# A change to a kernel

A Trainium2 kernel in Tile for eight cores. Each change is traced through the code before it is run; then its result is given, and at the end why.

## The inputs

From the reference program:

~~~python
kernel_name = 'mk_adaln_d1_jaxref_r8_e18a4b'
~~~

The reference program's inputs, by name, type and shape, before any split over the cores:

~~~text
L0_attn_x: bfloat16 [2, 1024, 256]
L0_attn_Wq: bfloat16 [256, 256]
L0_attn_Wk: bfloat16 [256, 256]
L0_attn_Wv: bfloat16 [256, 256]
L0_attn_Wg1: bfloat16 [256, 16]
L0_attn_Wg2: bfloat16 [16, 256]
L0_attn_bg2: bfloat16 [256]
L0_attn_Wgate: bfloat16 [256, 256]
L0_attn_norm_w: bfloat16 [16]
L0_attn_Wo: bfloat16 [256, 256]
L0_ffn_gate_w: bfloat16 [8, 256]
L0_ffn_expert_fc1: bfloat16 [8, 176, 256]
L0_ffn_expert_fc2: bfloat16 [8, 176, 256]
L0_ffn_expert_proj: bfloat16 [8, 256, 176]
L0_ffn_shared_fc1: bfloat16 [704, 256]
L0_ffn_shared_fc2: bfloat16 [704, 256]
L0_ffn_shared_proj: bfloat16 [256, 704]
L0_ffn_shared_gate_w: bfloat16 [1, 256]
L0_c: bfloat16 [2, 256]
L0_wmod: bfloat16 [256, 1536]
~~~

## The kernel

This version passes the check below. Parts that the changes do not touch are left out, as marked.

~~~python
import numpy as np
from concourse import bass, mybir
AF = mybir.ActivationFunctionType
ALU = mybir.AluOpType
AX = mybir.AxisListType
BF = mybir.dt.bfloat16
F32 = mybir.dt.float32
GROUPS = [list(range(8))]
EPS = 1e-5
C_ID = 0
C_U = 128
C_X0 = 256
C_X1 = 264
C_SU = 272
C_S1 = 400
C_BK = 528
C_RP = 656
C_CM = 784
C_ME = 848
C_N = 850
def _tables():
    p = np.arange(128)
# ... lines 23 to 42 left out
def input_shard_spec():
    e = ("core_a", "core_b", "hbm")
    return {
        "L0_attn_x": ("core_a", ("core_b", "hbm"), None),
        "L0_c": ("core_a", None),
        "L0_ffn_expert_fc1": (e, None, None),
        "L0_ffn_expert_fc2": (e, None, None),
        "L0_ffn_expert_proj": (e, None, None),
    }
def kernel(tc, ins, outs):
# ... lines 53 to 57 left out
    V, S, T, G = nc.vector, nc.scalar, nc.tensor, nc.gpsimd
    ET = mybir.EngineType
    with tc.sbuf_pool(name="sb", bufs=1) as sb, tc.psum_pool(name="ps", bufs=6) as pp, \
            tc.psum_pool(name="pso", bufs=1) as po, tc.sbuf_pool(name="wk", bufs=4) as wk, \
            tc.tile_pool(name="dram", bufs=1, space=bass.MemoryType.DRAM) as dp, \
            tc.manual_schedule(engines={ET.PE, ET.Activation, ET.DVE, ET.Pool, ET.SP}):
        def ps(shape, name, dt=F32):
            return pp.tile(shape, dt, name=name, tag="ps")
        def sbt(shape, name, dt=BF):
            return sb.tile(shape, dt, name=name)
        mine = [sbt([128, 768], f"mine{i}") for i in range(2)]
        W = [sbt([128, 8, 768], f"W{i}") for i in range(2)]
        st = sbt([128, 66], "st", F32)
        ST = sbt([128, 8, 66], "ST", F32)
        yt = [sbt([128, 256], "y0"), sbt([128, 128], "y1a"), sbt([128, 128], "y1b")]
        YT = [sbt([128, 8, 256], f"Y{t}") for t in range(2)]
        with tc.collective(replica_groups=GROUPS, shared_outs=[W[0][:], W[1][:], ST[:], YT[0][:], YT[1][:]], sems=6) as cc:
            D = nc.sync
# ... lines 76 to 82 left out
            def wload(key, name, eng=D):
                t = sbt([128, 2, 256], name)
                eng.dma_start(out=t[:], in_=ins[key].rearrange("(k p) n -> p k n", p=128))
                return t
# ... lines 87 to 109 left out
            nw = sbt([16, 1], "nw")
            D.dma_start(out=nw[:], in_=ins["L0_attn_norm_w"][:].unsqueeze(1))
            D.dma_start(out=fB[0:48, 0, :], in_=e1[128:176, :])
            D.dma_start(out=fB[0:48, 1, :], in_=e2[128:176, :])
# ... lines 114 to 124 left out
            G.dma_start(out=pAB[:, :, 176:256], in_=ins["L0_ffn_shared_proj"][:, bass.ds(pid * 80, 80)].rearrange("(k p) f -> p k f", p=128))
            fH = sbt([64, 2, 256], "fH")
            G.dma_start(out=fH[:, 0, :], in_=ins["L0_ffn_shared_fc1"][640:704, :])
            G.dma_start(out=fH[:, 1, :], in_=ins["L0_ffn_shared_fc2"][640:704, :])
            pH = sbt([128, 2, 64], "pH")
            G.dma_start(out=pH[:], in_=ins["L0_ffn_shared_proj"][:, 640:704].rearrange("(k p) f -> p k f", p=128))
            idn = ct[:, C_ID:C_ID + 128]
            dm = sbt([128, 512], "dm")
            V.memset(dm[:], 0.0)
# ... lines 134 to 137 left out
            nrow = sbt([1, 128], "nrow")
            V.memset(nrow[:], -1.0)
            onf = sbt([128, 128], "onf", F32)
            V.memset(onf[:], 1.0 / 256.0)
            Tq = sbt([128, 6, 66], "Tq", F32)
            V.memset(Tq[:], 0.0)
            Vz = sbt([128, 2, 2, 256], "Vz")
            G.memset(Vz[:], 0.0)
            gbase = G.snap((pid // 4) * 4)
            gquart = G.snap(pid % 4)
            gquart1 = G.snap(pid % 4 + 1)
            gquart2 = G.snap(pid % 4 + 2)
            PD = po.tile([128, 512], F32, name="PD", tag="O0")
            def dummy(n, N=512, to=None):
                to = ps([128, 512], "PE") if to is None else to
                for _ in range(n):
                    T.matmul(to[:, 0:N], dm[:, 0:128], dm[:, 0:N], start=True, stop=True)
            dummy(8, to=PD)
            bs = sbt([128, 2, 6], "bs", F32)
            mv = sbt([128, 2, 2], "mv", F32)
# ... lines 158 to 166 left out
            S.activation(rs1[:], ln1[:], AF.Exp, scale=-0.5)
            V.tensor_scalar(out=ce[:], in0=ce[:], scalar1=1.0, scalar2=None, op0=ALU.add)
            V.reciprocal(out=ce[:], in_=ce[:])
            sT = sbt([128, 2], "sT")
            V.tensor_tensor(out=sT[:], in0=ce[:], in1=cT[:], op=ALU.mult)
            xn = sbt([128, 2, 256], "xn")
            for t in range(2):
                V.tensor_scalar(out=xn[:, t, :], in0=x[:, t, :], scalar1=mv[:, t, 0:1], scalar2=rs1[:, t:t + 1], op0=ALU.subtract, op1=ALU.mult)
            me = sbt([128, 2], "me", F32)
            G.tensor_copy(out=me[:], in_=ct[:, C_ME:C_ME + 2])
            sTb = sbt([128, 2, 128], "sTb")
            G.tensor_copy(out=sTb[:], in_=sT[:].unsqueeze(2).to_broadcast([128, 2, 128]))
            idf = sbt([128, 128], "idf", F32)
            G.tensor_copy(out=idf[:], in_=idn)
            def modcol(b0, name):
                m = ps([128, 4], "pm")
                for j in range(4):
                    for k in range(2):
                        T.matmul(m[:, j:j + 1], wm[:, k, b0 + 128 * j:b0 + 128 * j + 128], sT[:, k:k + 1], start=(k == 0), stop=(k == 1))
                o = sbt([128, 4], name, F32)
                V.tensor_copy(out=o[:, 0:2], in_=m[:, 0:2])
                V.tensor_scalar(out=o[:, 2:4], in0=m[:, 2:4], scalar1=1.0, scalar2=None, op0=ALU.add)
                return o
# ... lines 190 to 226 left out
            def ga_mm(i):
                gm = ps([128, 256], f"gm{i}")
                b0 = (512, 1280)[i]
                for k in range(2):
                    T.matmul(gm[:], sTb[:, k, :], wm[:, k, b0:b0 + 256], start=(k == 0), stop=(k == 1))
                return gm
            def ga_abs(i, gm):
                S.activation(ga_a[:, i, :], gm[:], AF.Abs, scale=2.0)
            def ga_mul(i, gm):
                V.tensor_scalar(out=ga_s[:, i, :], in0=gm[:], scalar1=0.0, scalar2=0.5, op0=ALU.is_ge, op1=ALU.subtract)
                V.scalar_tensor_tensor(out=gax[:, i, :], in0=ga_a[:, i, :], scalar=0.5, in1=ga_s[:, i, :], op0=ALU.max, op1=ALU.mult)
            kt = ps([128, 2, 256], "kt")
            for t in range(2):
# ... lines 240 to 245 left out
            kT = po.tile([128, 2, 256], F32, name="kT", tag="O0")
# ... lines 247 to 249 left out
            qT = po.tile([128, 2, 256], F32, name="qT", tag="O1")
            for m in range(2):
                for k in range(2):
                    T.matmul(qT[:, m, :], wq[:, k, m * 128:m * 128 + 128], hT[:, k, :], start=(k == 0), stop=(k == 1))
            tA = ps([128, 768], "tA", BF)
            for i in range(2):
                for k in range(2):
                    T.transpose(tA[:, (2 * i + k) * 128:(2 * i + k) * 128 + 128], fA[:, i, k * 128:k * 128 + 128], idn)
            for k in range(2):
                T.transpose(tA[:, 512 + 128 * k:640 + 128 * k], pAB[:, k, 0:128], idn)
            gm0 = ga_mm(0)
            for t in range(2):
                V.tensor_tensor(out=sp[:, t, :], in0=uu[:, t, :], in1=nz[t][:], op=ALU.max)
            V.tensor_copy(out=mine[0][:], in_=tA[:])
            vt = sbt([128, 2, 256], "vt")
            S.copy(out=vt[:], in_=vp[:])
            ga_abs(0, gm0)
            V.tensor_scalar(out=ga_s[:, 0, :], in0=gm0[:], scalar1=0.0, scalar2=0.5, op0=ALU.is_ge, op1=ALU.subtract)
            for e in range(2):
                G.tensor_copy(out=Vz[:, e].rearrange("p t (h e v) -> p (t h) e v", e=2, v=16)[:, :, e, :],
                              in_=vt[:].rearrange("p t (h e v) -> p (t h) e v", e=2, v=16)[:, :, e, :])
            H = ps([128, 2, 256], "H")
            T.matmul(H[:, 0, :], ct[:, C_SU:C_SU + 128], sp[:, 0, :], start=True, stop=False)
            T.matmul(H[:, 0, :], ct[:, C_S1:C_S1 + 128], sp[:, 1, :], start=False, stop=True)
            T.matmul(H[:, 1, :], ct[:, C_SU:C_SU + 128], sp[:, 1, :], start=True, stop=True)
            Mp = ps([128, 68], "Mp")
            for k in range(2):
                for t in range(2):
                    T.matmul(Mp[:, 64 + k:65 + k], sp[:, t, k * 128:k * 128 + 128], ct[:, C_S1:C_S1 + 1], start=(t == 0), stop=(t == 1))
            T.matmul(Mp[:, 66:67], ct[0:16, C_RP:C_RP + 128], nw[:], start=True, stop=True)
            gt = [ps([128, 264], f"gt{k}") for k in range(2)]
            for k in range(2):
                for t in range(2):
                    T.matmul(gt[k][:, t * 128:t * 128 + 128], sp[:, t, k * 128:k * 128 + 128], ct[:, C_U:C_U + 128], start=True, stop=True)
                for t in range(2):
                    cx = C_X0 if t == 0 else C_X1
# ... lines 286 to 301 left out
            V.tensor_copy(out=nwf[:], in_=Mp[:, 66:67])
            dummy(2)
            for k in range(2):
                for t in range(2):
                    for r in range(4):
                        c0 = k * 128 + 32 * r
                        T.matmul(Mp[32 * r:32 * r + 32, 32 * k:32 * k + 32], Ke[:, t, c0:c0 + 32], vt[:, t, c0:c0 + 32], start=(t == 0), stop=(t == 1))
            eG = sbt([128, 2, 264], "eG", F32)
            Kh = sbt([128, 2, 256], "Kh")
            Qh = sbt([128, 2, 256], "Qh")
            for k in range(2):
                V.tensor_tensor(out=Kh[:, k, :], in0=kT[:, k, :], in1=eN[:, k, :], op=ALU.mult)
            V.tensor_tensor(out=st[:, 0:64].rearrange("p (k e v) -> p k e v", k=2, e=2), in0=Mp[:, 0:64].rearrange("p (k e v) -> p k e v", k=2, e=2),
                            in1=me[:].unsqueeze(1).unsqueeze(3).to_broadcast([128, 2, 2, 16]), op=ALU.mult)
            incS = cc.remote_dma_broadcast_einops(ST[:], st[:], remote_sem=cc.sems[1], repeat="R p f -> S p R f")
            incA = cc.remote_dma_broadcast_einops(W[0][:], mine[0][:], remote_sem=cc.sems[0], repeat="R p f -> S p R f")
            for k in range(2):
                S.activation(eG[:, k, :], gt[k][:], AF.Exp)
            for k in range(2):
                V.tensor_tensor(out=Qh[:, k, :], in0=qT[:, k, :], in1=eG[:, k, 0:256], op=ALU.mult)
            kp = ps([128, 2, 256], "kp", BF)
            for k in range(2):
                for t in range(2):
                    T.transpose(kp[:, t, k * 128:k * 128 + 128], Kh[:, k, t * 128:t * 128 + 128], idn)
            gl = sbt([128, 2, 256], "gl")
            ge = sbt([128, 2, 256], "ge", F32)
            gb_ = sbt([128, 2, 256], "gb_")
            S.activation(ge[:], gp[:], AF.Relu, bias=c40[:])
            S.activation(gl[:], gp[:], AF.Copy, scale=nwf[:])
            Kt = sbt([128, 2, 256], "Kt")
            S.copy(out=Kt[:], in_=kp[:])
            dummy(3)
            Qe = sbt([128, 2, 2, 256], "Qe")
            V.tensor_scalar(out=Qe[:, 0], in0=Qh[:], scalar1=me[:, 0:1], scalar2=None, op0=ALU.mult)
            V.tensor_scalar(out=Qe[:, 1], in0=Qh[:], scalar1=me[:, 1:2], scalar2=None, op0=ALU.mult)
            fc = sbt([128, 6, 2, 2], "fc", F32)
            meb = me[:].unsqueeze(1).unsqueeze(1)
            for n0, c in ((0, 0), (3, 1), (5, 2)):
                G.tensor_tensor(out=fc[:, n0:n0 + 1], in0=eG[:, :, 256 + c:257 + c].rearrange("p k c -> p c k").unsqueeze(3).to_broadcast([128, 1, 2, 2]),
                                in1=meb.to_broadcast([128, 1, 2, 2]), op=ALU.mult)
            for n, p, c in ((1, 0, 1), (4, 3, 2), (2, 1, 2)):
                G.tensor_tensor(out=fc[:, n:n + 1], in0=fc[:, p:p + 1], in1=eG[:, :, 256 + c:257 + c].rearrange("p k c -> p c k").unsqueeze(3).to_broadcast([128, 1, 2, 2]), op=ALU.mult)
            KV = [po.tile([128, 2, 2, 32], F32, name=f"KV{cp}", tag=f"O{cp}") for cp in range(2)]
            for t in range(2):
                for k in range(2):
                    for cp in range(2):
                        if t + cp == 2:
                            continue
                        P = slice(64 * cp, 64 * cp + 64)
                        for r in range(4):
                            c0 = k * 128 + 32 * r
                            T.matmul(KV[cp][32 * r:32 * r + 32, t, k, :], Kt[P, t, c0:c0 + 32], vt[P, t, c0:c0 + 32], start=True, stop=True)
            Sr = sbt([128, 6, 2, 32], "Sr")
            for j in range(3):
                kv = KV[j % 2][:, j // 2].rearrange("p k (e v) -> p (k e) v", v=16)
                n0, m = (0, 3, 5)[j], 3 - j
                V.tensor_tensor(out=Sr[:, n0:n0 + m].rearrange("p c k (e v) -> p c (k e) v", v=16), in0=kv.unsqueeze(1).to_broadcast([128, m, 4, 16]),
                                in1=fc[:, n0:n0 + m].rearrange("p c k e -> p c (k e)").unsqueeze(3).to_broadcast([128, m, 4, 16]), op=ALU.mult)
            AT = [ps([128, 2, 2, 2, 64], f"AT{r}") for r in range(4)]
            for t in range(2):
                for cp in range(2):
                    c0 = 128 * t + 64 * cp
                    for k in range(2):
                        for r in range(4):
                            T.matmul(AT[r][64 * cp:64 * cp + 64, t, k, :, :], Kh[32 * r:32 * r + 32, k, c0:c0 + 64],
                                     Qe[32 * r:32 * r + 32, :, k, c0:c0 + 64], start=True, stop=True)
            Qg = sbt([128, 2, 256], "Qg")
            for k in range(2):
                G.tensor_tensor(out=Qg[:, k, :].rearrange("p (c t l) -> p c t l", t=2, c=2), in0=Qh[:, k, :].rearrange("p (t c l) -> p c t l", t=2, c=2),
                                in1=eG[:, k, 260:264].rearrange("p (t c) -> p c t", t=2).unsqueeze(3).to_broadcast([128, 2, 2, 64]), op=ALU.mult)
            cm = ct[:, C_CM:C_CM + 64]
            Am = sbt([128, 4, 8, 64], "Am")
            Ae = sbt([128, 2, 8, 64], "Ae")
            cmb = cm.unsqueeze(1).to_broadcast([128, 8, 64])
            S.activation(ge[:], ge[:], AF.Exp, scale=-1.0, bias=c40[:])
            tB = ps([128, 768], "tB", BF)
            for i in range(2):
                for k in range(2):
                    T.transpose(tB[:, (2 * i + k) * 128:(2 * i + k) * 128 + 128], fB[:, i, k * 128:k * 128 + 128], idn)
            for k in range(2):
                T.transpose(tB[:, 512 + 128 * k:640 + 128 * k], pAB[:, k, 128:256], idn)
            for r in (2, 3):
                S.copy(out=Ae[:, r - 2], in_=AT[r][:].rearrange("p t k e l -> p (t k e) l"))
            for r in (0, 1):
                V.tensor_tensor(out=Am[:, r], in0=AT[r][:].rearrange("p t k e l -> p (t k e) l"), in1=cmb, op=ALU.mult)
            for r in (2, 3):
                V.tensor_tensor(out=Am[:, r], in0=Ae[:, r - 2], in1=cmb, op=ALU.mult)
            S.copy(out=mine[1][:], in_=tB[:])
            incB = cc.remote_dma_broadcast_einops(W[1][:], mine[1][:], remote_sem=cc.sems[2], repeat="R p f -> S p R f")
            S.activation(ge[:], ge[:], AF.Ln, bias=1.0)
            S.activation(gb_[:], ge[:], AF.Exp, scale=-1.0)
            gwp = ps([128, 2, 16], "gwp", BF)
            for k in range(2):
                T.transpose(gwp[:, k, 0:9], gw[:, k * 128:k * 128 + 128], idn[0:9, 0:9])
            m2 = modcol(768, "m2")
            gwT = sbt([128, 2, 9], "gwT", F32)
            V.tensor_copy(out=gwT[:], in_=gwp[:, :, 0:9])
            gwm = sbt([128, 2, 9], "gwm", F32)
            V.tensor_tensor(out=gwm[:], in0=gwT[:], in1=m2[:, 2:4].unsqueeze(2).to_broadcast([128, 2, 9]), op=ALU.mult)
            gm1 = ga_mm(1)
            ga_abs(1, gm1)
            dummy(2)
            cc.wait_inc(cc.sems[1], incS, acquire=[ST[:]])
            S0b = sbt([128, 3, 2, 32], "S0b")
            G.tensor_copy(out=Tq[:, 3:6, :], in_=ST[:, bass.ds(gbase, 3), :])
            G.tensor_copy(out=S0b[:, 2].rearrange("p k f -> p (k f)").unsqueeze(1), in_=Tq[:, bass.ds(gquart2, 1), 0:64])
            d2 = sbt([128, 3, 2], "d2", F32)
            G.tensor_copy(out=d2[:, 0:2, :], in_=Tq[:, bass.ds(gquart1, 2), 64:66])
            G.tensor_tensor(out=S0b[:, 1].unsqueeze(1), in0=Tq[:, bass.ds(gquart1, 1), 0:64].rearrange("p o (k f) -> p o k f", k=2),
                            in1=d2[:, 1:2, :].unsqueeze(3).to_broadcast([128, 1, 2, 32]), op=ALU.mult)
            G.tensor_tensor(out=d2[:, 2, :], in0=d2[:, 0, :], in1=d2[:, 1, :], op=ALU.mult)
            G.tensor_tensor(out=S0b[:, 0].unsqueeze(1), in0=Tq[:, bass.ds(gquart, 1), 0:64].rearrange("p o (k f) -> p o k f", k=2),
                            in1=d2[:, 2:3, :].unsqueeze(3).to_broadcast([128, 1, 2, 32]), op=ALU.mult)
            O = [po.tile([128, 2, 128], F32, name=f"O{t}", tag=f"O{t}") for t in range(2)]
            def av(r, last=False):
                for t in range(2):
                    for k in range(2):
                        for e in range(2):
                            for cp in range(2):
                                P = slice(64 * cp, 64 * cp + 64)
                                T.matmul(O[cp][32 * r:32 * r + 32, k, 64 * t:64 * t + 64], Vz[P, e, t, k * 128 + 32 * r:k * 128 + 32 * r + 32],
                                         Am[P, r, t * 4 + k * 2 + e, :], start=False, stop=(r == 3 and t == 1 and k == 1 and e == 1))
            def s0_mm(i):
                for t in range(2):
                    for k in range(2):
                        for r in range(4):
                            R = slice(32 * r, 32 * r + 32)
                            T.matmul(O[t][R, k, :], S0b[R, i, k, :], Qg[R, k, t * 128:t * 128 + 128], start=(i == 2 and k == 0), stop=(i == 0 and k == 1 and r < 3))
            s0_mm(2)
            for n, c in ((0, 1), (1, 2), (2, 3), (3, 2), (4, 3), (5, 3)):
                t, cp = c // 2, c % 2
                for k in range(2):
                    for r in range(4):
                        R = slice(32 * r, 32 * r + 32)
                        T.matmul(O[cp][R, k, 64 * t:64 * t + 64], Sr[R, n, k, :], Qh[R, k, 128 * t + 64 * cp:128 * t + 64 * cp + 64], start=False, stop=False)
            av(0)
            dummy(1)
            av(1)
            s0_mm(1)
            av(2)
            s0_mm(0)
            av(3)
            dummy(2)
            V.scalar_tensor_tensor(out=gax[:, 0, :], in0=ga_a[:, 0, :], scalar=0.5, in1=ga_s[:, 0, :], op0=ALU.max, op1=ALU.mult)
            gs = sbt([128, 2, 256], "gs")
            V.tensor_tensor(out=gs[:], in0=gl[:], in1=gb_[:], op=ALU.mult)
            sq = sbt([128, 2, 2, 128], "sq")
            rr = sbt([128, 2, 2, 128], "rr", F32)
            rb = sbt([128, 2, 2, 128], "rb")
            og0 = sbt([128, 2, 2, 128], "og0")
            og = sbt([128, 2, 2, 128], "og")
            x1 = sbt([128, 2, 256], "x1", F32)
            xb = sbt([128, 2, 256], "xb")
            h2 = sbt([128, 2, 256], "h2")
            x1T = sbt([128, 2, 2, 128], "x1T", F32)
            mv2 = sbt([128, 2, 2], "mv2", F32)
            rs2 = sbt([128, 2], "rs2", F32)
            gwc = sbt([128, 2, 9], "gwc", F32)
            krow = sbt([128, 9], "krow", F32)
            for t in range(2):
                S.activation(sq[:, t], O[t][:], AF.Square)
            wog = sbt([128, 2, 256], "wog")
            G.tensor_tensor(out=wog[:], in0=wo[:], in1=gax[:, 0:1, :].to_broadcast([128, 2, 256]), op=ALU.mult)
            for t in range(2):
                V.tensor_tensor(out=og0[:, t].rearrange("p k (u l) -> p k u l", u=2), in0=O[t][:].rearrange("p k (u l) -> p k u l", u=2),
                                in1=gs[:].rearrange("p k (u c l) -> p c k u l", u=2, c=2)[:, t], op=ALU.mult)
            ga_mul(1, gm1)
            ssl = []
            for t in range(2):
                ss = ps([128, 2, 128], "ss")
                ssl.append(ss)
                for k in range(2):
                    T.matmul(ss[:, k, :], ct[:, C_BK:C_BK + 128], sq[:, t, k, :], start=True, stop=True)
            for t in range(2):
                S.activation(rr[:, t], ssl[t][:], AF.Ln, bias=eps[:])
                S.activation(rb[:, t], rr[:, t], AF.Exp, scale=-0.5)
            dummy(2)
            gc = ps([128, 2, 16], "gc")
            for k in range(2):
                T.matmul(gc[:, 0, 0:9], onf[:], gwm[:, k, :], start=(k == 0), stop=(k == 1))
            for k in range(2):
                T.matmul(gc[:, 1, 0:9], m2[:, k:k + 1].to_broadcast([128, 128]), gwT[:, k, :], start=(k == 0), stop=(k == 1))
            Atl = []
            for t in range(2):
                V.tensor_tensor(out=og[:, t], in0=og0[:, t], in1=rb[:, t], op=ALU.mult)
                At = ps([128, 256], "At")
                Atl.append(At)
                for k in range(2):
                    T.matmul(At[:], og[:, t, k, :], wog[:, k, :], start=(k == 0), stop=(k == 1))
                if t == 0:
                    V.tensor_tensor(out=x1[:, 0, :], in0=At[:], in1=xr[:, 0, :], op=ALU.add)
            wH = sbt([128, 256], "wH")
            wHp = sbt([64, 256], "wHp")
            tHH = ps([128, 2, 256], "tHH", BF)
            tH = tHH[:, 0, :].rearrange("p (a f) -> p a f", f=64)
            for i in range(2):
                for k in range(2):
                    T.transpose(tH[:, 2 * i + k, :], fH[:, i, k * 128:k * 128 + 128], idn[0:64, 0:64])
            for k in range(2):
                T.transpose(tHH[0:64, 1, 128 * k:128 * k + 128], pH[:, k, :], idn)
            b2 = sbt([128, 2, 6], "b2", F32)
            def rstd2(t):
                V.bn_aggr(out=mv2[:, t, :], in_=b2[:, t, :])
                S.activation(rs2[:, t:t + 1], mv2[:, t, 1:2], AF.Ln, bias=eps[:])
                S.activation(rs2[:, t:t + 1], rs2[:, t:t + 1], AF.Exp, scale=-0.5)
            def router_T(t):
                hf = ps([128, 2, 128], "hf")
                for k in range(2):
                    T.transpose(hf[:, k, :], x1[:, t, k * 128:k * 128 + 128], idf[:])
                return hf
            V.bn_stats(out=b2[:, 0, :], in_=x1[:, 0, :])
            V.tensor_tensor(out=x1[:, 1, :], in0=Atl[1][:], in1=xr[:, 1, :], op=ALU.add)
            rstd2(0)
            V.tensor_tensor(out=gwc[:], in0=gwm[:], in1=gc[:, 0:1, 0:9].to_broadcast([128, 2, 9]), op=ALU.subtract)
            V.tensor_copy(out=krow[:], in_=gc[:, 1, 0:9])
            V.bn_stats(out=b2[:, 1, :], in_=x1[:, 1, :])
            hfs = [router_T(t) for t in range(2)]
            dummy(3)
            rstd2(1)
            V.tensor_scalar(out=xb[:, 0, :], in0=x1[:, 0, :], scalar1=mv2[:, 0, 0:1], scalar2=rs2[:, 0:1], op0=ALU.subtract, op1=ALU.mult)
            S.preload_act_table_set("silu_and_others")
            V.tensor_copy(out=x1T[:, 0], in_=hfs[0][:])
            S.copy(out=x1T[:, 1], in_=hfs[1][:])
            cc.wait_inc(cc.sems[0], incA, acquire=[W[0][:]])
            for r0 in (0, 4):
                G.tensor_tensor(out=W[0][:, r0:r0 + 4, 512:768], in0=W[0][:, r0:r0 + 4, 512:768],
                                in1=gax[:, 1:2, :].to_broadcast([128, 4, 256]), op=ALU.mult)
            cc.wait_inc(cc.sems[2], incB, acquire=[W[1][:]])
            for r0 in (0, 4):
                G.tensor_tensor(out=W[1][:, r0:r0 + 4, 512:768], in0=W[1][:, r0:r0 + 4, 512:768],
                                in1=gax[:, 1:2, :].to_broadcast([128, 4, 256]), op=ALU.mult)
            def post3(t):
                V.tensor_scalar(out=xb[:, t, :], in0=x1[:, t, :], scalar1=mv2[:, t, 0:1], scalar2=rs2[:, t:t + 1], op0=ALU.subtract, op1=ALU.mult)
            def post4(t):
                hp = ps([128, 2, 128], "hp", BF)
                for k in range(2):
                    T.transpose(hp[:, k, :], xb[:, t, k * 128:k * 128 + 128], idn)
                for k in range(2):
                    V.tensor_scalar(out=h2[:, k, t * 128:t * 128 + 128], in0=hp[:, k, :], scalar1=m2[:, 2 + k:3 + k], scalar2=m2[:, k:k + 1], op0=ALU.mult, op1=ALU.add)
            lg = []
            def router_mm():
                l = ps([128, 2, 16], "lg")
                lg.append(l)
                for t in range(2):
                    for k in range(2):
                        T.matmul(l[:, t, 0:9], x1T[:, t, k, :], gwc[:, k, :], start=(k == 0), stop=(k == 1))
            combT = sbt([9, 2, 128], "combT")
            def w2(n, name, dt=F32):
                return sbt([128, 2, n], name, dt)
            l9, m8, dd, th, tsg, den, ex, sm, mk = (w2(n, nm) for n, nm in ((9, "l9"), (8, "m8"), (8, "dd"), (8, "th"), (1, "tsg"), (8, "den"), (8, "ex"), (1, "sm"), (8, "mk")))
            cb = w2(9, "cb", BF)
            def router_a():
                V.tensor_tensor(out=l9[:], in0=lg[0][:, :, 0:9], in1=rs2[:].unsqueeze(2).to_broadcast([128, 2, 9]), op=ALU.mult)
                V.tensor_tensor(out=l9[:], in0=l9[:], in1=krow[:].unsqueeze(1).to_broadcast([128, 2, 9]), op=ALU.add)
                for t in range(2):
                    V.max(out=m8[:, t, :], in_=l9[:, t, 0:8])
                V.tensor_tensor(out=dd[:], in0=l9[:, :, 0:8], in1=m8[:, :, 0:1].to_broadcast([128, 2, 8]), op=ALU.subtract)
                S.activation(th[:], dd[:], AF.Tanh, scale=0.5)
                S.activation(tsg[:], l9[:, :, 8:9], AF.Tanh, scale=0.5)
            def router_b():
                V.tensor_scalar(out=den[:], in0=th[:], scalar1=-1.0, scalar2=1.0, op0=ALU.mult, op1=ALU.add)
                V.reciprocal(out=den[:], in_=den[:])
                V.scalar_tensor_tensor(out=ex[:], in0=th[:], scalar=1.0, in1=den[:], op0=ALU.add, op1=ALU.mult)
                V.tensor_reduce(out=sm[:], in_=ex[:], op=ALU.add, axis=AX.X)
                V.reciprocal(out=sm[:], in_=sm[:])
                V.tensor_tensor(out=mk[:], in0=l9[:, :, 0:8], in1=m8[:, :, 1:2].to_broadcast([128, 2, 8]), op=ALU.is_ge)
                V.tensor_tensor(out=mk[:], in0=mk[:], in1=ex[:], op=ALU.mult)
                V.tensor_tensor(out=cb[:, :, 0:8], in0=mk[:], in1=sm[:].to_broadcast([128, 2, 8]), op=ALU.mult)
                V.tensor_scalar(out=cb[:, :, 8:9], in0=tsg[:], scalar1=0.5, scalar2=0.5, op0=ALU.mult, op1=ALU.add)
            def router_c():
                ctp = ps([9, 2, 128], "ctp", BF)
                for t in range(2):
                    T.transpose(ctp[:, t, :], cb[:, t, :], idn)
                V.tensor_copy(out=combT[:], in_=ctp[:])
            MO = {}
            GR = [(0, 0), (0, 4), (1, 0), (1, 4)]
            def up(t, g, us):
                w, r0 = GR[g]
                hh = [ps([128, 4, 128], f"h{i}") for i in range(2)]
                for i in range(2):
                    for j in range(4):
                        for k in range(2):
                            T.matmul(hh[i][:, j, :], W[w][:, r0 + j, (2 * i + k) * 128:(2 * i + k) * 128 + 128], h2[:, k, t * 128:t * 128 + 128],
                                     start=(k == 0), stop=(k == 1))
                s = wk.tile([128, 4, 128], BF, name="s", tag="s")
                S.activation(s[:], hh[0][:], AF.Silu)
                us.append((s, hh[1]))
            def u_mul(t, g, us):
                s, h = us[g]
                u = sbt([128, 4, 128], f"u{t}{g}")
                V.tensor_tensor(out=u[:], in0=s[:], in1=h[:], op=ALU.mult)
                us[g] = u
            def uph(t, us):
                h1 = ps([64, 2, 128], "h1h")
                for i in range(2):
                    for k in range(2):
                        T.matmul(h1[:, i, :], wH[:, (2 * i + k) * 64:(2 * i + k) * 64 + 64], h2[:, k, t * 128:t * 128 + 128], start=(k == 0), stop=(k == 1))
                s = wk.tile([64, 128], BF, name="sh", tag="sh")
                S.activation(s[:], h1[:, 0, :], AF.Silu)
                u = sbt([64, 128], f"uh{t}")
                V.tensor_tensor(out=u[:], in0=s[:], in1=h1[:, 1, :], op=ALU.mult)
                us.append(u)
            CB = [sbt([128, 8, 2, 128], f"CB{w}") for w in range(2)]
            CBH = sbt([64, 2, 128], "CBH")
            cbd = dp.tile([9, 256], BF, name="cbd")
            def comb_load():
                D.dma_start(out=cbd[:, :], in_=combT[:].rearrange("e t l -> e (t l)"))
                D.dma_start(out=CB[0][:].rearrange("p r t l -> p r (t l)"), in_=cbd[0:8, :].unsqueeze(0).to_broadcast([128, 8, 256]))
                D.dma_start(out=CB[1][0:48].rearrange("p r t l -> p r (t l)"), in_=cbd[0:8, :].unsqueeze(0).to_broadcast([48, 8, 256]))
                D.dma_start(out=CB[1][48:128].rearrange("p r t l -> p r (t l)"), in_=cbd[8:9, :].unsqueeze(0).to_broadcast([80, 8, 256]))
                D.dma_start(out=CBH[:].rearrange("p t l -> p (t l)"), in_=cbd[8:9, :].to_broadcast([64, 256]))
            def comb(t, g, us):
                w, r0 = GR[g]
                V.tensor_tensor(out=us[g][:], in0=us[g][:], in1=CB[w][:, r0:r0 + 4, t, :], op=ALU.mult)
            def combh(t, us):
                V.tensor_tensor(out=us[4][:], in0=us[4][:], in1=CBH[:, t, :], op=ALU.mult)
            def down(t, g, us, first=False, last=False, cols=slice(0, 256)):
                if first and t not in MO:
                    MO[t] = po.tile([128, 256], F32, name=f"MO{t}", tag=f"O{t}")
                d = slice(512 + cols.start, 512 + cols.stop)
                if g == 4:
                    T.matmul(MO[t][:, cols], us[4][:], wHp[:, cols], start=first, stop=last)
                    return
                w, r0 = GR[g]
                for j in range(4):
                    T.matmul(MO[t][:, cols], us[g][:, j, :], W[w][:, r0 + j, d], start=(first and j == 0), stop=(last and j == 3))
            od = out.rearrange("b t c -> (b t) c").rearrange("(r t u l) c -> t u l r c", t=2, u=2, l=64)
            def store(u, cols):
                for t, eng in ((0, nc.sync), (1, S)):
                    eng.dma_start(out=od[t, u, :, :, cols], in_=YT[u][64 * t:64 * t + 64, :, cols])
            incY = [0, 0]
            def fin(i, t, cols):
                y = yt[i]
                V.tensor_tensor(out=y[:], in0=MO[t][:, cols], in1=x1[:, t, cols], op=ALU.add)
                incY[t] += 0
                iy = cc.remote_dma_broadcast_einops(YT[t][:, :, cols], y[:], remote_sem=cc.sems[3 + i], repeat="R p f -> S p R f")
                return iy
            u0, u1 = [], []
            A = slice(0, 256)
            post4(0)
            post3(1)
            up(0, 0, u0)
            post4(1)
            router_mm()
            up(0, 1, u0)
            router_a()
            u_mul(0, 0, u0)
            S.copy(out=wH[:], in_=tHH[:, 0, :])
            V.tensor_tensor(out=wHp[:], in0=tHH[0:64, 1, :], in1=gax[0:64, 1, :], op=ALU.mult)
            up(0, 2, u0)
            router_b()
            u_mul(0, 1, u0)
            up(0, 3, u0)
            u_mul(0, 2, u0)
            router_c()
            comb_load()
            uph(0, u0)
            u_mul(0, 3, u0)
            up(1, 0, u1)
            u_mul(1, 0, u1)
            up(1, 1, u1)
            u_mul(1, 1, u1)
            up(1, 2, u1)
            u_mul(1, 2, u1)
            up(1, 3, u1)
            comb(0, 0, u0)
            u_mul(1, 3, u1)
            comb(0, 1, u0)
            uph(1, u1)
            comb(0, 2, u0)
            comb(0, 3, u0)
            combh(0, u0)
            down(0, 0, u0, first=True)
            down(0, 1, u0)
            down(0, 2, u0)
            down(0, 3, u0)
            down(0, 4, u0, last=True)
            comb(1, 0, u1)
            comb(1, 1, u1)
# ... lines 681 to 683 left out
            combh(1, u1)
            cc.wait_inc(cc.sems[3], i0, acquire=[YT[0][:]])
            store(0, slice(0, 256))
            ii = []
# ... lines 688 to 692 left out
            for i in range(2):
                cc.wait_inc(cc.sems[4 + i], ii[i], acquire=[YT[1][:]])
            store(1, slice(0, 256))
~~~

## The check

Each version is built for the chip and then run in the instruction-level simulator with its race detector on. The run must end, and the outputs must be finite and agree with the reference within bounds. A version can fail by a data race, a semaphore race, a deadlock, NaN or inf, wrong values, a read of memory that it has not written, or a refusal by the build. The simulator fills memory that was never written with NaN and refuses most reads of bytes that still belong to an earlier tile. Tile gives a tile its slot at its first write; tiles of one tag take their slots in the order in which the code first writes them, while other ready work may be reordered; a deadlock over slots is found when the kernel is built.

## Change 1, to the kernel above

~~~diff
--- before.py
+++ after.py
@@ -141,8 +141,8 @@
             V.memset(onf[:], 1.0 / 256.0)
             Tq = sbt([128, 6, 66], "Tq", F32)
             V.memset(Tq[:], 0.0)
-            Vz = sbt([128, 2, 2, 256], "Vz")
-            G.memset(Vz[:], 0.0)
+            V2 = sbt([128, 4, 256], "V2")
+            G.memset(V2[:], 0.0)
             gbase = G.snap((pid // 4) * 4)
             gquart = G.snap(pid % 4)
             gquart1 = G.snap(pid % 4 + 1)
@@ -265,9 +265,15 @@
             S.copy(out=vt[:], in_=vp[:])
             ga_abs(0, gm0)
             V.tensor_scalar(out=ga_s[:, 0, :], in0=gm0[:], scalar1=0.0, scalar2=0.5, op0=ALU.is_ge, op1=ALU.subtract)
+            Vd = sbt([128, 2, 256], "Vd")
             for e in range(2):
-                G.tensor_copy(out=Vz[:, e].rearrange("p t (h e v) -> p (t h) e v", e=2, v=16)[:, :, e, :],
-                              in_=vt[:].rearrange("p t (h e v) -> p (t h) e v", e=2, v=16)[:, :, e, :])
+                D.dma_start(out=Vd[64 * e:64 * e + 64], in_=vt[64 - 64 * e:128 - 64 * e])
+            def v2(src, x):
+                for e in range(2):
+                    P = slice(64 * e, 64 * e + 64)
+                    G.tensor_copy(out=V2[P].rearrange("p (t c) (h e v) -> p c t h e v", c=2, e=2, v=16)[:, e ^ x, :, :, e, :],
+                                  in_=src[P].rearrange("p t (h e v) -> p t h e v", e=2, v=16)[:, :, :, e, :])
+            v2(vt, 0)
             H = ps([128, 2, 256], "H")
             T.matmul(H[:, 0, :], ct[:, C_SU:C_SU + 128], sp[:, 0, :], start=True, stop=False)
             T.matmul(H[:, 0, :], ct[:, C_S1:C_S1 + 128], sp[:, 1, :], start=False, stop=True)
@@ -311,6 +317,9 @@
             Qh = sbt([128, 2, 256], "Qh")
             for k in range(2):
                 V.tensor_tensor(out=Kh[:, k, :], in0=kT[:, k, :], in1=eN[:, k, :], op=ALU.mult)
+            Kz = sbt([128, 2, 2, 256], "Kz")
+            for e in range(2):
+                V.tensor_scalar(out=Kz[:, e], in0=Kh[:], scalar1=me[:, e:e + 1], scalar2=None, op0=ALU.mult)
             V.tensor_tensor(out=st[:, 0:64].rearrange("p (k e v) -> p k e v", k=2, e=2), in0=Mp[:, 0:64].rearrange("p (k e v) -> p k e v", k=2, e=2),
                             in1=me[:].unsqueeze(1).unsqueeze(3).to_broadcast([128, 2, 2, 16]), op=ALU.mult)
             incS = cc.remote_dma_broadcast_einops(ST[:], st[:], remote_sem=cc.sems[1], repeat="R p f -> S p R f")
@@ -330,10 +339,7 @@
             S.activation(gl[:], gp[:], AF.Copy, scale=nwf[:])
             Kt = sbt([128, 2, 256], "Kt")
             S.copy(out=Kt[:], in_=kp[:])
-            dummy(3)
-            Qe = sbt([128, 2, 2, 256], "Qe")
-            V.tensor_scalar(out=Qe[:, 0], in0=Qh[:], scalar1=me[:, 0:1], scalar2=None, op0=ALU.mult)
-            V.tensor_scalar(out=Qe[:, 1], in0=Qh[:], scalar1=me[:, 1:2], scalar2=None, op0=ALU.mult)
+            v2(Vd, 1)
             fc = sbt([128, 6, 2, 2], "fc", F32)
             meb = me[:].unsqueeze(1).unsqueeze(1)
             for n0, c in ((0, 0), (3, 1), (5, 2)):
@@ -357,14 +363,12 @@
                 n0, m = (0, 3, 5)[j], 3 - j
                 V.tensor_tensor(out=Sr[:, n0:n0 + m].rearrange("p c k (e v) -> p c (k e) v", v=16), in0=kv.unsqueeze(1).to_broadcast([128, m, 4, 16]),
                                 in1=fc[:, n0:n0 + m].rearrange("p c k e -> p c (k e)").unsqueeze(3).to_broadcast([128, m, 4, 16]), op=ALU.mult)
-            AT = [ps([128, 2, 2, 2, 64], f"AT{r}") for r in range(4)]
-            for t in range(2):
-                for cp in range(2):
-                    c0 = 128 * t + 64 * cp
-                    for k in range(2):
-                        for r in range(4):
-                            T.matmul(AT[r][64 * cp:64 * cp + 64, t, k, :, :], Kh[32 * r:32 * r + 32, k, c0:c0 + 64],
-                                     Qe[32 * r:32 * r + 32, :, k, c0:c0 + 64], start=True, stop=True)
+            AT = [ps([128, 4, 2, 64], f"AT{r}") for r in range(4)]
+            for k in range(2):
+                for c in range(4):
+                    for r in range(4):
+                        T.matmul(AT[r][:, c, k, :], Kz[32 * r:32 * r + 32, :, k, 64 * c:64 * c + 64],
+                                 Qh[32 * r:32 * r + 32, k, 64 * c:64 * c + 64], start=True, stop=True)
             Qg = sbt([128, 2, 256], "Qg")
             for k in range(2):
                 G.tensor_tensor(out=Qg[:, k, :].rearrange("p (c t l) -> p c t l", t=2, c=2), in0=Qh[:, k, :].rearrange("p (t c l) -> p c t l", t=2, c=2),
@@ -381,13 +385,12 @@
             for k in range(2):
                 T.transpose(tB[:, 512 + 128 * k:640 + 128 * k], pAB[:, k, 128:256], idn)
             for r in (2, 3):
-                S.copy(out=Ae[:, r - 2], in_=AT[r][:].rearrange("p t k e l -> p (t k e) l"))
+                S.copy(out=Ae[:, r - 2], in_=AT[r][:].rearrange("p c k l -> p (c k) l"))
             for r in (0, 1):
-                V.tensor_tensor(out=Am[:, r], in0=AT[r][:].rearrange("p t k e l -> p (t k e) l"), in1=cmb, op=ALU.mult)
+                V.tensor_tensor(out=Am[:, r], in0=AT[r][:].rearrange("p c k l -> p (c k) l"), in1=cmb, op=ALU.mult)
             for r in (2, 3):
                 V.tensor_tensor(out=Am[:, r], in0=Ae[:, r - 2], in1=cmb, op=ALU.mult)
             S.copy(out=mine[1][:], in_=tB[:])
-            incB = cc.remote_dma_broadcast_einops(W[1][:], mine[1][:], remote_sem=cc.sems[2], repeat="R p f -> S p R f")
             S.activation(ge[:], ge[:], AF.Ln, bias=1.0)
             S.activation(gb_[:], ge[:], AF.Exp, scale=-1.0)
             gwp = ps([128, 2, 16], "gwp", BF)
@@ -400,7 +403,15 @@
             V.tensor_tensor(out=gwm[:], in0=gwT[:], in1=m2[:, 2:4].unsqueeze(2).to_broadcast([128, 2, 9]), op=ALU.mult)
             gm1 = ga_mm(1)
             ga_abs(1, gm1)
-            dummy(2)
+            wH = sbt([128, 256], "wH")
+            wHp = sbt([64, 256], "wHp")
+            tHH = ps([128, 2, 256], "tHH", BF)
+            tH = tHH[:, 0, :].rearrange("p (a f) -> p a f", f=64)
+            for i in range(2):
+                for k in range(2):
+                    T.transpose(tH[:, 2 * i + k, :], fH[:, i, k * 128:k * 128 + 128], idn[0:64, 0:64])
+            for k in range(2):
+                T.transpose(tHH[0:64, 1, 128 * k:128 * k + 128], pH[:, k, :], idn)
             cc.wait_inc(cc.sems[1], incS, acquire=[ST[:]])
             S0b = sbt([128, 3, 2, 32], "S0b")
             G.tensor_copy(out=Tq[:, 3:6, :], in_=ST[:, bass.ds(gbase, 3), :])
@@ -412,15 +423,13 @@
             G.tensor_tensor(out=d2[:, 2, :], in0=d2[:, 0, :], in1=d2[:, 1, :], op=ALU.mult)
             G.tensor_tensor(out=S0b[:, 0].unsqueeze(1), in0=Tq[:, bass.ds(gquart, 1), 0:64].rearrange("p o (k f) -> p o k f", k=2),
                             in1=d2[:, 2:3, :].unsqueeze(3).to_broadcast([128, 1, 2, 32]), op=ALU.mult)
+            incB = cc.remote_dma_broadcast_einops(W[1][:], mine[1][:], remote_sem=cc.sems[2], repeat="R p f -> S p R f")
             O = [po.tile([128, 2, 128], F32, name=f"O{t}", tag=f"O{t}") for t in range(2)]
-            def av(r, last=False):
-                for t in range(2):
+            def av(r):
+                for c in range(4):
                     for k in range(2):
-                        for e in range(2):
-                            for cp in range(2):
-                                P = slice(64 * cp, 64 * cp + 64)
-                                T.matmul(O[cp][32 * r:32 * r + 32, k, 64 * t:64 * t + 64], Vz[P, e, t, k * 128 + 32 * r:k * 128 + 32 * r + 32],
-                                         Am[P, r, t * 4 + k * 2 + e, :], start=False, stop=(r == 3 and t == 1 and k == 1 and e == 1))
+                        T.matmul(O[c % 2][32 * r:32 * r + 32, k, 64 * (c // 2):64 * (c // 2) + 64], V2[:, c, k * 128 + 32 * r:k * 128 + 32 * r + 32],
+                                 Am[:, r, c * 2 + k, :], start=False, stop=(r == 3 and c >= 2 and k == 1))
             def s0_mm(i):
                 for t in range(2):
                     for k in range(2):
@@ -443,8 +452,11 @@
             av(3)
             dummy(2)
             V.scalar_tensor_tensor(out=gax[:, 0, :], in0=ga_a[:, 0, :], scalar=0.5, in1=ga_s[:, 0, :], op0=ALU.max, op1=ALU.mult)
+            ga_mul(1, gm1)
             gs = sbt([128, 2, 256], "gs")
             V.tensor_tensor(out=gs[:], in0=gl[:], in1=gb_[:], op=ALU.mult)
+            V.tensor_copy(out=wH[:], in_=tHH[:, 0, :])
+            V.tensor_tensor(out=wHp[:], in0=tHH[0:64, 1, :], in1=gax[0:64, 1, :], op=ALU.mult)
             sq = sbt([128, 2, 2, 128], "sq")
             rr = sbt([128, 2, 2, 128], "rr", F32)
             rb = sbt([128, 2, 2, 128], "rb")
@@ -465,7 +477,6 @@
             for t in range(2):
                 V.tensor_tensor(out=og0[:, t].rearrange("p k (u l) -> p k u l", u=2), in0=O[t][:].rearrange("p k (u l) -> p k u l", u=2),
                                 in1=gs[:].rearrange("p k (u c l) -> p c k u l", u=2, c=2)[:, t], op=ALU.mult)
-            ga_mul(1, gm1)
             ssl = []
             for t in range(2):
                 ss = ps([128, 2, 128], "ss")
@@ -490,15 +501,6 @@
                     T.matmul(At[:], og[:, t, k, :], wog[:, k, :], start=(k == 0), stop=(k == 1))
                 if t == 0:
                     V.tensor_tensor(out=x1[:, 0, :], in0=At[:], in1=xr[:, 0, :], op=ALU.add)
-            wH = sbt([128, 256], "wH")
-            wHp = sbt([64, 256], "wHp")
-            tHH = ps([128, 2, 256], "tHH", BF)
-            tH = tHH[:, 0, :].rearrange("p (a f) -> p a f", f=64)
-            for i in range(2):
-                for k in range(2):
-                    T.transpose(tH[:, 2 * i + k, :], fH[:, i, k * 128:k * 128 + 128], idn[0:64, 0:64])
-            for k in range(2):
-                T.transpose(tHH[0:64, 1, 128 * k:128 * k + 128], pH[:, k, :], idn)
             b2 = sbt([128, 2, 6], "b2", F32)
             def rstd2(t):
                 V.bn_aggr(out=mv2[:, t, :], in_=b2[:, t, :])
@@ -516,12 +518,17 @@
             V.tensor_copy(out=krow[:], in_=gc[:, 1, 0:9])
             V.bn_stats(out=b2[:, 1, :], in_=x1[:, 1, :])
             hfs = [router_T(t) for t in range(2)]
-            dummy(3)
+            S.copy(out=x1T[:, 0], in_=hfs[0][:])
             rstd2(1)
             V.tensor_scalar(out=xb[:, 0, :], in0=x1[:, 0, :], scalar1=mv2[:, 0, 0:1], scalar2=rs2[:, 0:1], op0=ALU.subtract, op1=ALU.mult)
+            V.tensor_copy(out=x1T[:, 1], in_=hfs[1][:])
             S.preload_act_table_set("silu_and_others")
-            V.tensor_copy(out=x1T[:, 0], in_=hfs[0][:])
-            S.copy(out=x1T[:, 1], in_=hfs[1][:])
+            lg = ps([128, 2, 16], "lg")
+            def router_mm(t):
+                for k in range(2):
+                    T.matmul(lg[:, t, 0:9], x1T[:, t, k, :], gwc[:, k, :], start=(k == 0), stop=(k == 1))
+            dummy(1)
+            router_mm(0)
             cc.wait_inc(cc.sems[0], incA, acquire=[W[0][:]])
             for r0 in (0, 4):
                 G.tensor_tensor(out=W[0][:, r0:r0 + 4, 512:768], in0=W[0][:, r0:r0 + 4, 512:768],
@@ -532,26 +539,21 @@
                                 in1=gax[:, 1:2, :].to_broadcast([128, 4, 256]), op=ALU.mult)
             def post3(t):
                 V.tensor_scalar(out=xb[:, t, :], in0=x1[:, t, :], scalar1=mv2[:, t, 0:1], scalar2=rs2[:, t:t + 1], op0=ALU.subtract, op1=ALU.mult)
-            def post4(t):
+            def post4a(t):
                 hp = ps([128, 2, 128], "hp", BF)
                 for k in range(2):
                     T.transpose(hp[:, k, :], xb[:, t, k * 128:k * 128 + 128], idn)
+                return hp
+            def post4b(t, hp):
                 for k in range(2):
                     V.tensor_scalar(out=h2[:, k, t * 128:t * 128 + 128], in0=hp[:, k, :], scalar1=m2[:, 2 + k:3 + k], scalar2=m2[:, k:k + 1], op0=ALU.mult, op1=ALU.add)
-            lg = []
-            def router_mm():
-                l = ps([128, 2, 16], "lg")
-                lg.append(l)
-                for t in range(2):
-                    for k in range(2):
-                        T.matmul(l[:, t, 0:9], x1T[:, t, k, :], gwc[:, k, :], start=(k == 0), stop=(k == 1))
             combT = sbt([9, 2, 128], "combT")
             def w2(n, name, dt=F32):
                 return sbt([128, 2, n], name, dt)
             l9, m8, dd, th, tsg, den, ex, sm, mk = (w2(n, nm) for n, nm in ((9, "l9"), (8, "m8"), (8, "dd"), (8, "th"), (1, "tsg"), (8, "den"), (8, "ex"), (1, "sm"), (8, "mk")))
             cb = w2(9, "cb", BF)
             def router_a():
-                V.tensor_tensor(out=l9[:], in0=lg[0][:, :, 0:9], in1=rs2[:].unsqueeze(2).to_broadcast([128, 2, 9]), op=ALU.mult)
+                V.tensor_tensor(out=l9[:], in0=lg[:, :, 0:9], in1=rs2[:].unsqueeze(2).to_broadcast([128, 2, 9]), op=ALU.mult)
                 V.tensor_tensor(out=l9[:], in0=l9[:], in1=krow[:].unsqueeze(1).to_broadcast([128, 2, 9]), op=ALU.add)
                 for t in range(2):
                     V.max(out=m8[:, t, :], in_=l9[:, t, 0:8])
@@ -638,16 +640,16 @@
                 return iy
             u0, u1 = [], []
             A = slice(0, 256)
-            post4(0)
+            hp0 = post4a(0)
+            router_mm(1)
+            post4b(0, hp0)
             post3(1)
             up(0, 0, u0)
-            post4(1)
-            router_mm()
-            up(0, 1, u0)
+            hp1 = post4a(1)
             router_a()
             u_mul(0, 0, u0)
-            S.copy(out=wH[:], in_=tHH[:, 0, :])
-            V.tensor_tensor(out=wHp[:], in0=tHH[0:64, 1, :], in1=gax[0:64, 1, :], op=ALU.mult)
+            post4b(1, hp1)
+            up(0, 1, u0)
             up(0, 2, u0)
             router_b()
             u_mul(0, 1, u0)
~~~

### Trace

1. Hunks in order.
 - `Vz` [128,2,2,256] becomes `V2` [128,4,256], zeroed on G.
 - `Vd` is added, filled by two D DMAs from `vt`; helper `v2` is called on `vt`, x=0.
 - `Kz` [128,2,2,256] is two V multiplies of `Kh` by `me`.
 - `dummy(3)` and `Qe` go; `v2(Vd, 1)` takes their place.
 - `AT[r]` becomes [128,4,2,64], tag "ps", with 32 matmuls.
 - The `Ae`/`Am` reads follow the new shape; `incB` leaves this place.
 - `dummy(2)` goes; `wH`, `wHp`, `tHH` and their transposes move up.
 - `incB` (sems[2]) now follows the `S0b` work; `av` is rewritten.
 - `ga_mul(1, gm1)`, the `wH` copy and `wHp` move up.
 - The x1T copies swap engines; `dummy(3)` goes, `dummy(1)` comes; `lg` becomes one tile.
 - `post4` splits; `router_mm(t)` is called twice; the main order shifts.

2. Layout of `AT`. Stationary `Kz[32r:32r+32, :, k, 64c:64c+64]` has 2×64 = 128 columns, so output row is 64e+l with l the key position. Moving `Qh[..., 64c:64c+64]` gives N=64. Output `AT[r][:, c, k, :]` spans 128 partitions and 64 fp32. The tile is 4·2·64·4 = 2048 bytes, one bank exactly. First trip k=0,c=0,r=0 writes columns 0–63; last trip k=1,c=3 writes 448–511. All 512 columns are written before `"p c k l -> p (c k) l"` reads them. The old code masked Q by `me[:, e]` and the new one masks K; the factor enters the same product once, so each score is unchanged.

3. Do the four row tiles collide? `r` selects both the row strip and the bank `AT[r]`, so different row tiles never share a bank. Between TensorE writes, the Trainium skill's PSUM page forbids different row tiles of one tiling mode in one bank × quadrant at once. Within one `r` the row strip is the same. Each matmul has start and stop, so clearing bits loses nothing.

4. Does `V2` hold the values these rows need? Row 64e+l, chunk c=2t+cp, must hold v at position 64c+l for head half e only.
 - x=0, e=0: `V2[0:64]`, c index 0, half 0, from `vt[0:64, t]`, positions 128t+l: chunk 2t.
 - x=0, e=1: `V2[64:128]`, c index 1, half 1, from `vt[64:128, t]`: chunk 2t+1.
 - `Vd[0:64] = vt[64:128]` and `Vd[64:128] = vt[0:64]`, by `64 - 64 * e:128 - 64 * e`.
 - x=1, e=0: c index 1, half 0, from `Vd[0:64]`: chunk 2t+1.
 - x=1, e=1: c index `1 ^ 1` = 0, half 1, from `Vd[64:128]`: chunk 2t.

 All four (e, cp) pairs are covered once; the remaining halves stay zero by `G.memset(V2[:], 0.0)`. The views are partition plus (t, h, v), shapes 64×2×8×16 on both sides, with partitions from dim 0.

5. Is `V2` ordered? The memset and the copies are all on G over the same partitions, so each Q7 core rewrites only its own 16. The GPSIMD page's warning concerns partitions written by a different core; here core 4 handles partitions 64–79 in both. `Vd` crosses halves by DMA, which Tile orders after `S.copy(out=vt[:], in_=vp[:])` and before `v2(Vd, 1)` by semaphore. The D queue holds only loads before it, as far as the printed lines show, so G cannot wait on something behind itself.

6. `av`. Stationary `V2[:, c, k*128+32r : +32]` has K=128, M=32; moving `Am[:, r, c*2+k, :]`; output `O[c % 2][32r:32r+32, k, 64*(c//2): +64]`. For c=0 that is O[0], columns 0–63; c=3 gives O[1], 64–127. The old pair (cp, t) went to `O[cp]`, column 64t: the same place. The sum over 128 rows adds both halves e, which the old loop did with two matmuls. `Am` index c*2+k matches the (c k) flattening in step 2.

7. Accumulation flags. `start=(i == 2 and k == 0)` in `s0_mm(2)` comes first in each quadrant and is unchanged. For r=3 the stop falls at c=2,k=1 for O[0] and c=3,k=1 for O[1], the last writes of each. For r<3 `s0_mm(0)` closes after av(0..2). An `av` matmul uses all 128 rows, so it cannot run beside a 32-row tile on the same rows; the mixing of row tiles in the O bank is less than before.

8. Does `cm` still fit? It is applied on key row l in both 64-row halves. Formerly the halves were cp=0 and cp=1, both needing the same causal mask inside a chunk; now they are e=0 and e=1, needing that same mask. The table is in `_tables`, partly left out, but correctness of the old halves forces them equal.

9. `incB` later. Its send now stands after `cc.wait_inc(cc.sems[1], incS, ...)`. Could cores wait in a ring? `incS` is sent by every core before that wait and reads `st`; the wait for sems[2] comes later still. sems[0], [1] and [2] are distinct, and `mine[1]` is written once. No cycle and no shared count arises.

10. The "ps" slots, six. Sequence: kp, AT0–AT3, tB, gwp, pm, gm1, tHH, PE, PE, ss0, ss1, PE, gc, At0, At1, hf0, hf1, PE, lg, hp0, h0, h1, hp1, h0', h1'.
 - AT0–AT3 need tiles whose printed reads (gt by `eG`, Mp by `st`, gp, kp by `Kt`) all precede them in code. H's reads lie in omitted lines, yet those too precede.
 - pm, six after AT0, waits at most for `Am[:, 0]`, earlier on V.
 - gm1 is six after AT1; tHH is six after AT2, read by `S.copy` into `Ae`, earlier.
 - The PE six after gm1 needs at most `ga_mul(1, gm1)`, now before `og0`. On V it needs only gm1 and `ga_a`.
 - gc, six after tHH, needs at most the `wH` copy and `wHp`, also before `og0`. `wHp` reads `gax[0:64, 1, :]`, written by the `ga_mul(1, gm1)` a few lines above.

11. The tail of the ring. Is `lg` held too long? lg takes slot s; h1' is six later and needs at most router_a's read of `lg[:, :, 0:9]`. On V the order is post4b(0), post3(1), router_a, u_mul(0,0), post4b(1); router_a needs `router_mm(1)`, which T issues before `up(0,0)`. So the read that frees lg does not wait for `up(0,1)`. `up(0,3)` needs at most the slots of h1 and hp1, freed by u_mul(0,0) and post4b(1), both earlier in code. hp1's transposes need `post3(1)`, which V runs first. No wait points backward.

12. Router reads. `x1T[:, 0]` by S and `x1T[:, 1]` by V come before `router_mm(0)` and `router_mm(1)`; `gwc` precedes both. The start of t=1 clears the bits of lg's bank, but the t=0 group is already closed and its data stay. Only columns 0:9 are read, all written.

13. Stationary legality. Is a stationary pattern of 2 runs of 64 with a gap of 512 elements from start to start accepted? The operand format is one start with step/count pairs, so it is encodable. The TensorE page says fast weight load turns on at 128 non-fp32 weights and states its range for a column step; the Trainium skill does not say how two runs are treated. This remains a small open risk.

14. Leftovers. `Vz` and `Qe` have no printed reader left. `Kz` and `V2` match the sizes of what they replace; `Vd` adds 1024 bytes per partition, small growth. `me` is written by G well before `Kz`. `up(0,1)` after `post4b(1)` reads only h2's first half for t=0.

15. Weighing. No failing line was found. The riskiest new access is `av` reading all rows of `V2`, half of which arrive through the `Vd` swap; `v2(Vd, 1)` with index `e ^ x` closes it. The remaining doubt is a refusal of the two-run stationary operand. The forecast is a pass.

Verdict before the run: it passes the check (chance of passing: 83 in 100).

### Result

The version was refused by the build.

~~~text
AssertionError: matmul: the stationary operand (lhsT) lowers to [[1024, 32], [512, 2], [1, 64]], which must be a [K, M] pattern with exactly one free dimension (got 3 dims including the partition dim); slice or rearrange lhsT so its free dims merge (the compiler back end: "RHS AP can only have one free dimension")
~~~

## Trying a fix

Step 13 left this open. In `Kz` [128, 2, 2, 256], 1024 is the row, 512 the step between halves `e`, 64 one key run; the gap prevents merging. The halves must adjoin per `k`, `c`, so the layout changes. `V2`'s stationary slice already has one run.

~~~diff
--- before.py
+++ after.py
@@ -318,7 +318,7 @@
             for k in range(2):
                 V.tensor_tensor(out=Kh[:, k, :], in0=kT[:, k, :], in1=eN[:, k, :], op=ALU.mult)
-            Kz = sbt([128, 2, 2, 256], "Kz")
+            Kz = sbt([128, 2, 4, 128], "Kz")
             for e in range(2):
-                V.tensor_scalar(out=Kz[:, e], in0=Kh[:], scalar1=me[:, e:e + 1], scalar2=None, op0=ALU.mult)
+                V.tensor_scalar(out=Kz[:, :, :, 64 * e:64 * e + 64], in0=Kh[:].rearrange("p k (c l) -> p k c l", l=64), scalar1=me[:, e:e + 1], scalar2=None, op0=ALU.mult)
             V.tensor_tensor(out=st[:, 0:64].rearrange("p (k e v) -> p k e v", k=2, e=2), in0=Mp[:, 0:64].rearrange("p (k e v) -> p k e v", k=2, e=2),
                             in1=me[:].unsqueeze(1).unsqueeze(3).to_broadcast([128, 2, 2, 16]), op=ALU.mult)
@@ -368,5 +368,5 @@
                 for c in range(4):
                     for r in range(4):
-                        T.matmul(AT[r][:, c, k, :], Kz[32 * r:32 * r + 32, :, k, 64 * c:64 * c + 64],
+                        T.matmul(AT[r][:, c, k, :], Kz[32 * r:32 * r + 32, k, c, :],
                                  Qh[32 * r:32 * r + 32, k, 64 * c:64 * c + 64], start=True, stop=True)
             Qg = sbt([128, 2, 256], "Qg")
~~~

Each stationary slice becomes 32 partitions by one run of 128 elements, with column 64e+l as before. The two multiplies fill all 1024 elements per partition, so the SBUF total stays the same. The refusal ended the build early, so a later fault may still show: the `Vd` swap, the copies into `V2` that start at partition 64, or the reordered tail. The printed slot order shows no cycle, so a pass is likelier. Chance of passing: 80 in 100.

The patched version passed the check.

The pass confirms both hunks together: the build accepts the packed stationary operand, and the values and checks hold in the simulator; the patched version was not run on a chip. The patch cures the fault at its source, adds no order and gives up nothing of the change. The `V2` memset, followed by the copies that start at partition 64, is another place to look at for order between Q7 cores.

## Why change 1 failed

The rule that decides comes from the build's own message: outside DoubleRow mode, the stationary operand of a matmul must have exactly one free dimension after lowering. Two free dimensions that each hold more than one element merge only if the outer step equals the inner step times the inner count; here 512 is not 1·64. The count of columns, 2·64 = 128, is not at fault. Before the change the plain run `Kh[32 * r:32 * r + 32, k, c0:c0 + 64]` was stationary, and the two-run `Qe` slice was the moving operand; that protected these lines.

On a chip. The build refuses this version, so no program exists and nothing reaches a chip.

The trace in hindsight. Step 13 failed. It described the right operand, "2 runs of 64 with a gap of 512 elements", then held that "it is encodable" because an operand is a start with step/count pairs. That argument covers the general operand format, not the narrower rule for lhsT. The step left the matter a "small open risk", which step 15 outweighed with a pass.

The printed code gave a hint, since the change swapped which side carries the two runs. In the printed code before the change, no stationary operand of a matmul needs two unmerged free dimensions. Step 2 checked rows, columns and bank but not the legality of the operand.

Step 5 was also wrong, though it did not decide the result: the Q7 cores of a Pool instruction are counted from the operand's start partition. In the `v2` copies that start at partition 64, core 0 serves partitions 64–79, while core 4 serves them in the memset of `V2`. Two different cores therefore write the same 16 partitions, and the claim that each core "rewrites only its own 16" does not settle their order. The patched version leaves those lines as they were, and its pass in the simulator does not prove that order on a chip.

To carry over. When a change moves a multi-run slice from the moving to the stationary side of a matmul, work out the [step, count] pairs of lhsT from the tile's declared shape and, outside DoubleRow mode, check that its free dimensions merge into one.
